# A change to a kernel

A Trainium2 kernel in Tile for eight cores. Each change is traced through the code before it is run; then its result is given, and at the end why.

## The inputs

From the reference program:

~~~python
kernel_name = 'mk_xattn_ffn_d1_seqx_r8_50bb1d'
~~~

The reference program's inputs, by name, type and shape, before any split over the cores:

~~~text
x: bfloat16 [64, 64, 256]
ctx_2048: bfloat16 [64, 64, 256]
L0_xattn_q_w: bfloat16 [256, 256]
L0_xattn_q_b: bfloat16 [256]
L0_xattn_k_w: bfloat16 [256, 256]
L0_xattn_k_b: bfloat16 [256]
L0_xattn_v_w: bfloat16 [256, 256]
L0_xattn_v_b: bfloat16 [256]
L0_xattn_k_img_w: bfloat16 [256, 256]
L0_xattn_k_img_b: bfloat16 [256]
L0_xattn_v_img_w: bfloat16 [256, 256]
L0_xattn_v_img_b: bfloat16 [256]
L0_xattn_o_w: bfloat16 [256, 256]
L0_xattn_o_b: bfloat16 [256]
L0_xattn_norm_q_w: bfloat16 [256]
L0_xattn_norm_k_w: bfloat16 [256]
L0_xattn_norm_k_img_w: bfloat16 [256]
L0_ffn_gate_w: bfloat16 [8, 256]
L0_ffn_w1: bfloat16 [8, 352, 256]
L0_ffn_w2: bfloat16 [8, 256, 176]
~~~

## The kernel

This version passes the check below.

~~~python
from contextlib import ExitStack
from concourse import mybir, bass
from concourse.replica_groups import get_cc_xor_peer_info
BF = mybir.dt.bfloat16
F16 = mybir.dt.float16
F32 = mybir.dt.float32
I32 = mybir.dt.int32
ACT = mybir.ActivationFunctionType
ALU = mybir.AluOpType
AX = mybir.AxisListType
ENG = mybir.EngineType
def input_shard_spec():
    cores = ("core_a", "core_b", "hbm")
    return {"x": (cores, None, None), "ctx_2048": (cores, None, None)}
class Plan:
    CAP = {"A": 6, "Y": 2}
    WARM_COLUMNS = 3600
    WINDOW = 3413
    IF_ENGINES = ("PE", "ACT", "DVE")
    def __init__(self):
        self.t = {}
    def add(self, name, eng, dur, deps, fn, alloc=None, free=None, boost=0, n=1, cols=0, gap=None):
        assert name not in self.t, name
        engs = dict(eng) if isinstance(eng, dict) else {eng: dur}
        self.t[name] = dict(name=name, engs=engs, dur=min(engs.values()), deps=list(deps), fn=fn, alloc=alloc, free=free, boost=boost, n=n, cols=cols, gap=gap or {}, i=len(self.t))
    def arrival(self, name, at):
        self.add(name, None, at, [], None)
    def lat(self, prod, cons, p_eng, c_eng):
        if p_eng is None:
            return 0
        if prod in self.t[cons]["gap"]:
            return self.t[cons]["gap"][prod]
        if p_eng == c_eng:
            return 60 if p_eng == "PE" else 130
        return {"PE": 200, "ACT": 190}.get(p_eng, 170)
    def order(self):
        t = self.t
        users = {n: [] for n in t}
        for n, k in t.items():
            for d in k["deps"]:
                users[d].append(n)
        path = {}
        def longest(n):
            if n not in path:
                path[n] = t[n]["dur"] + t[n]["boost"] + max([longest(u) + max(180, t[u]["gap"].get(n, 0)) for u in users[n]], default=0)
            return path[n]
        for n in t:
            longest(n)
        end, where, clock, out = {}, {}, {}, []
        for n, k in t.items():
            if None in k["engs"]:
                end[n], where[n] = k["dur"], None
        left = {n for n in t if n not in end}
        slots = {tag: [] for tag in self.CAP}
        held = {}
        while left:
            best = None
            for n in left:
                k = t[n]
                if any(d not in end for d in k["deps"]):
                    continue
                bank_at = 0
                if k["alloc"]:
                    rel = slots[k["alloc"]]
                    for j in range(k["n"]):
                        prev = len(rel) + j - self.CAP[k["alloc"]]
                        if prev >= 0:
                            if prev >= len(rel) or rel[prev] is None:
                                bank_at = None
                                break
                            bank_at = max(bank_at, rel[prev] + 170)
                    if bank_at is None:
                        continue
                pick = None
                if "IF" in k["engs"]:
                    at = max([clock[e] for e in self.IF_ENGINES] + [end[d] for d in k["deps"]])
                    pick = (at + k["dur"], at, "IF")
                for e, dur in k["engs"].items() if pick is None else ():
                    at = max([clock.get(e, 0), bank_at] + [end[d] + self.lat(d, n, where[d], e) for d in k["deps"]])
                    if pick is None or at + dur < pick[0]:
                        pick = (at + dur, at, e)
                fin, at, e = pick
                key = (at // 60, -path[n], k["i"])
                if best is None or key < best[0]:
                    best = (key, at, n, e, fin)
            if best is None:
                raise RuntimeError("plan is stuck: %s" % sorted(left)[:20])
            _, at, n, e, fin = best
            k = t[n]
            left.discard(n)
            end[n], where[n], clock[e] = fin, e, fin
            if e == "IF":
                for other in self.IF_ENGINES:
                    clock[other] = fin
            if k["alloc"]:
                held[n] = [(k["alloc"], len(slots[k["alloc"]]) + j) for j in range(k["n"])]
                slots[k["alloc"]] += [None] * k["n"]
            for owner in k["free"] or ():
                for tag, j in held[owner] if isinstance(owner, str) else [held[owner[0]][owner[1]]]:
                    slots[tag][j] = fin
            out.append((at, k["i"], n))
        out.sort()
        self.start = {n: at for at, _, n in out}
        self.where = where
        prev, recent, fill = 0, [], {}
        for at, _, n in out:
            k = t[n]
            if where[n] != "PE":
                continue
            if k["alloc"] and at < self.fill_until:
                now = sum(c for a, c in recent if a > at - self.WINDOW)
                want = -(-(self.WARM_COLUMNS - now) // 512)
                m = max(0, min(want, int((at - prev - 60) // 265)))
                if m:
                    fill[n] = m
                    recent.append((at, 512 * m))
            recent.append((at, k["cols"]))
            prev = end[n]
        return [(t[n], where[n], fill.get(n, 0)) for _, _, n in out]
def kernel(tc, ins, outs):
    nc = tc.nc
    V, S, G, T = nc.vector, nc.scalar, nc.gpsimd, nc.tensor
    with (
        tc.sbuf_pool(name="sb", bufs=1) as sb,
        tc.sbuf_pool(name="wk", bufs=8) as wk,
        tc.psum_pool(name="psA", bufs=6) as pa,
        tc.psum_pool(name="psY", bufs=2) as py,
        tc.manual_schedule(engines={ENG.PE, ENG.Activation, ENG.DVE, ENG.Pool, ENG.SP}),
    ):
        body(tc, nc, V, S, G, T, sb, wk, pa, py, ins, outs)
def body(tc, nc, V, S, G, T, sb, wk, pa, py, ins, outs):
    def bank(tag, dt=F32):
        ps = (pa if tag == "A" else py).tile([128, 512 if dt == F32 else 1024], dt, name="ps" + tag, tag=tag)
        if dt == F32:
            for _ in range(live.pop("fill", 0)):
                T.matmul(ps[:], ones[:, 0:128], ones[:], start=True, stop=True, skip_group_check=True)
        return ps
    live = {}
    def tile(shape, dt, name):
        return sb.tile(shape, dt, name=name)
    x_d = ins["x"][:, :, :].flatten_outer_dims().rearrange("(t p) d -> p t d", p=128)
    ctx_d = ins["ctx_2048"][:, :, :].flatten_outer_dims()
    w1v = ins["L0_ffn_w1"][:, :, :].flatten_outer_dims()
    x_sb = tile([128, 4, 256], BF, "x_sb")
    ctxT = tile([128, 2, 512], BF, "ctxT")
    wT = {n: tile([128, 2, 256], BF, "wT_" + n) for n in ["k_img", "q", "v_img", "o"]}
    w1T = [tile([128, 2, 1408], BF, f"w1T{i}") for i in range(2)]
    w2n = tile([128, 8, 2, 176], BF, "w2n")
    rowsA = tile([4, 256], BF, "rowsA")
    rowsB = tile([10, 256], BF, "rowsB")
    ident = tile([128, 128], BF, "ident")
    identh = tile([128, 128], F16, "identh")
    ones = tile([128, 512], BF, "ones")
    eps5 = tile([128, 1], F32, "eps5")
    eps6 = tile([128, 1], F32, "eps6")
    nhalf = tile([128, 1], F32, "nhalf")
    vblk = tile([128, 8, 8, 34], BF, "vblk")
    mask2 = tile([128, 2], F32, "mask2")
    S.preload_act_table_set("natural_log_exp_and_others")
    for h in range(2):
        S.dma_start(out=x_sb[:, 2 * h : 2 * h + 2], in_=x_d[:, 2 * h : 2 * h + 2])
    nc.sync.dma_start_transpose(out=ctxT[:], in_=ctx_d)
    for n in ["k_img", "q", "v_img", 0, "o", 1]:
        if n in wT:
            nc.sync.dma_start_transpose(out=wT[n][:], in_=ins[f"L0_xattn_{n}_w"][:, :])
        else:
            nc.sync.dma_start_transpose(out=w1T[n][:], in_=w1v[n * 1408 : (n + 1) * 1408, :])
    V.memset(ones[:], 1.0)
    V.memset(vblk[:], 0.0)
    V.memset(vblk[0:64, :, :, 32:33], 1.0)
    V.memset(vblk[64:128, :, :, 33:34], 1.0)
    V.memset(eps5[:], 1e-5)
    V.memset(eps6[:], 1e-6)
    V.memset(nhalf[:], -0.5)
    def row(dst, i, n):
        G.dma_start(out=dst[i : i + 1, :], in_=ins[f"L0_xattn_{n}"][:].rearrange("(o d) -> o d", o=1))
    one_g = tile([128, 128], BF, "one_g")
    m_a = tile([128, 2], F32, "m_a")
    G.memset(one_g[:], 1.0)
    G.affine_select(ident[:], one_g[:], [[-1, 128]], ALU.is_equal, 0.0, base=0, channel_multiplier=1)
    for i, n in enumerate(["k_img_b", "q_b", "norm_q_w", "norm_k_img_w"]):
        row(rowsA, i, n)
    for i, n in enumerate(["v_img_b", "o_b"]):
        row(rowsB, i, n)
    G.dma_start(out=rowsB[2:10, :], in_=ins["L0_ffn_gate_w"][:, :])
    G.dma_start(out=w2n[:], in_=ins["L0_ffn_w2"][:, :, :].rearrange("e (p c) i -> p e c i", c=2))
    for r in range(4):
        rg = slice(32 * r, 32 * r + 32)
        G.affine_select(m_a[rg], one_g[rg, 0:2], [[-16, 2]], ALU.is_ge, 0.0, base=0, channel_multiplier=1)
        G.affine_select(mask2[rg], m_a[rg], [[16, 2]], ALU.is_ge, 0.0, base=15, channel_multiplier=-1)
    G.tensor_copy(identh[:], ident[:])
    warm = bank("A")
    for _ in range(8):
        T.matmul(warm[:], ones[:, 0:128], ones[:], start=True, stop=True)
    st1 = tile([128, 4, 6], F32, "st1")
    mv1 = tile([128, 4, 2], F32, "mv1")
    rs1 = tile([128, 4], F32, "rs1")
    xn = tile([128, 4, 256], BF, "xn")
    xnT = tile([128, 2, 512], BF, "xnT")
    raw = {n: tile([128, 2, 512], BF, "raw_" + n) for n in "kq"}
    sq = {n: tile([128, 2, 512], BF, "sq_" + n) for n in "kq"}
    ln = {n: tile([128, 512], F32, "ln_" + n) for n in "kq"}
    rr = {n: tile([128, 512], BF, "rr_" + n) for n in "kq"}
    nT = {n: tile([128, 2, 512], BF, "nT_" + n) for n in "kq"}
    kblk = tile([128, 2, 8, 2, 64], BF, "kblk")
    hm = tile([128, 2, 2, 64], BF, "hm")
    vecA = tile([128, 2, 4], F32, "vecA")
    vecB = tile([128, 2, 10], BF, "vecB")
    wqk = tile([128, 2], F32, "wqk")
    ob = tile([1, 256], BF, "ob")
    pT = [[tile([128, 2, 2, 2, 64], BF, f"pT{h}{r}") for r in range(4)] for h in range(2)]
    rec = tile([128, 4, 8, 2], F32, "rec")
    at = [tile([128, 256], BF, f"at{t}") for t in range(4)]
    aT = [tile([128, 256], BF, f"aT{t}") for t in range(4)]
    st2 = [tile([128, 6], F32, f"st2{t}") for t in range(4)]
    mv2 = [tile([128, 2], F32, f"mv2{t}") for t in range(4)]
    rs2 = [tile([128, 1], F32, f"rs2{t}") for t in range(4)]
    nb2 = [tile([128, 1], F32, f"nb2{t}") for t in range(4)]
    h2 = [tile([128, 256], F16, f"h2{t}") for t in range(4)]
    x1 = tile([128, 4, 256], F32, "x1")
    h2T = tile([128, 2, 512], F16, "h2T")
    cmb = tile([128, 512], BF, "cmb")
    m8 = tile([128, 4, 8], F32, "m8")
    dd = tile([128, 4], F32, "dd")
    w2nd = tile([128, 4], F32, "w2nd")
    ca = tile([128, 4, 8], F32, "ca")
    cb = tile([128, 4, 8], F32, "cb")
    cw = tile([128, 4, 8, 16], BF, "cw")
    w2r = tile([128, 2, 11, 128], BF, "w2r")
    w1r = tile([128, 2, 2, 11, 128], BF, "w1r")
    w2T = tile([128, 11, 2, 128], BF, "w2T")
    every = tile([128, 4, 8, 256], BF, "every")
    o_t = [tile([128, 256], BF, f"o{t}") for t in range(4)]
    plan = Plan()
    stack = ExitStack()
    def copy(E, out, in_):
        (S.copy if E == "ACT" else V.tensor_copy)(out, in_)
    E256, E512, E128 = {"ACT": 264, "DVE": 335}, {"ACT": 478, "DVE": 600}, {"ACT": 158, "DVE": 200}
    def task(name, eng, dur, deps=(), **kw):
        def put(fn):
            plan.add(name, eng, dur, deps, fn, **kw)
            return fn
        return put
    plan.arrival("x0", 3500)
    plan.arrival("x1", 3900)
    plan.arrival("ctx", 3100)
    plan.arrival("wk", 4350)
    plan.arrival("wq", 5300)
    plan.arrival("wv", 6400)
    plan.arrival("wo", 11000)
    plan.arrival("w1a", 9700)
    plan.arrival("w1b", 13500)
    plan.arrival("w2n", 10500)
    plan.arrival("rowsA", 4400)
    plan.arrival("rowsB", 5600)
    plan.arrival("gateB", 6500)
    plan.arrival("pool0", 6300)
    @task("vecA_T", "PE", 60, ["rowsA"], alloc="Y")
    def _(E):
        live["vecA"] = bank("Y", BF)
        for c in range(2):
            T.transpose(live["vecA"][:, c * 4 : (c + 1) * 4], rowsA[:, c * 128 : (c + 1) * 128], ident[0:4, 0:4])
    @task("vecA", {"ACT": 75, "DVE": 75}, 75, ["vecA_T"], free=["vecA_T"])
    def _(E):
        copy(E, vecA[:], live["vecA"][:, 0:8])
    @task("wqk", "DVE", 71, ["vecA"])
    def _(E):
        V.scalar_tensor_tensor(out=wqk[:], in0=vecA[:, :, 2], scalar=0.25, in1=vecA[:, :, 3], op0=ALU.mult, op1=ALU.mult)
    @task("hm", "DVE", 290, ["wqk", "pool0"])
    def _(E):
        for m in range(2):
            V.tensor_scalar(hm[:, m], mask2[:].unsqueeze(2).to_broadcast([128, 2, 64]), wqk[:, m : m + 1], None, ALU.mult)
    @task("vecB_T", "PE", 80, ["gateB", "rowsB"], alloc="Y")
    def _(E):
        live["vecB"] = bank("Y", BF)
        for c in range(2):
            T.transpose(live["vecB"][:, c * 10 : (c + 1) * 10], rowsB[:, c * 128 : (c + 1) * 128], ident[0:10, 0:10])
    @task("vecB", {"ACT": 75, "DVE": 75}, 75, ["vecB_T"], free=["vecB_T"])
    def _(E):
        copy(E, vecB[:], live["vecB"][:, 0:20])
    @task("ob_mm", "PE", 400, ["vecB", "wo"], alloc="Y")
    def _(E):
        ps = live["ob"] = bank("Y")
        for c in range(2):
            T.matmul(ps[0:1, 0:256], vecB[:, c, 0:1], wT["o"][:, c, :], start=(c == 0), stop=False)
        T.matmul(ps[0:1, 0:256], ident[0:10, 1:2], rowsB[:, :], start=False, stop=True)
    @task("ob", E256, 0, ["ob_mm"], free=["ob_mm"])
    def _(E):
        copy(E, ob[:], live["ob"][0:1, 0:256])
    wv = wT["v_img"][:].rearrange("p c (g s d) -> p c s g d", s=2, d=16)
    HS = [slice(0, 256), slice(256, 512)]
    def scores_T(ps, col, h, r, j, first):
        i, m, b = j // 4, (j // 2) % 2, j % 2
        rg = slice(32 * r, 32 * r + 32)
        q0 = h * 256 + i * 128 + b * 64
        T.matmul(
            ps[:, col : col + 64], kblk[rg, m, 4 * h + 2 * i + b].rearrange("p s k -> p (s k)"), nT["q"][rg, m, q0 : q0 + 64],
            start=first, stop=True, skip_group_check=True, tile_position=(32 * r, 0),
        )
    for h in range(2):
        hs = HS[h]
        t0 = 2 * h
        for t in (t0, t0 + 1):
            @task(f"bn{t}", "DVE", 335, [f"x{h}"])
            def _(E, t=t):
                V.bn_stats(out=st1[:, t, :], in_=x_sb[:, t, :])
            @task(f"ag{t}", "DVE", 75, [f"bn{t}"])
            def _(E, t=t):
                V.bn_aggr(out=mv1[:, t, :], in_=st1[:, t, :])
            @task(f"xn{t}", "DVE", 256, [f"rs1{h}"])
            def _(E, t=t):
                V.tensor_scalar(xn[:, t, :], x_sb[:, t, :], mv1[:, t, 0:1], rs1[:, t : t + 1], ALU.subtract, ALU.mult)
        @task(f"rs1l{h}", "ACT", 190, [f"ag{t0}", f"ag{t0 + 1}"])
        def _(E, sl=slice(t0, t0 + 2)):
            S.activation(rs1[:, sl], mv1[:, sl, 1], ACT.Ln, bias=eps5[:])
        @task(f"rs1{h}", "ACT", 95, [f"rs1l{h}"])
        def _(E, sl=slice(t0, t0 + 2)):
            S.activation(rs1[:, sl], rs1[:, sl], ACT.Exp, scale=-0.5)
        @task(f"xT{h}", "PE", 270, [f"xn{t0}", f"xn{t0 + 1}"], alloc="A", cols=512)
        def _(E, h=h):
            ps = live["xT", h] = bank("A", BF)
            for i in range(2):
                for c in range(2):
                    T.transpose(ps[:, c * 256 + i * 128 : c * 256 + (i + 1) * 128], xn[:, 2 * h + i, c * 128 : (c + 1) * 128], ident[:])
        @task(f"xTe{h}", E512, 0, [f"xT{h}"], free=[f"xT{h}"])
        def _(E, h=h, hs=hs):
            copy(E, xnT[:, :, hs], live["xT", h][:, 0:512].rearrange("p (c q) -> p c q", c=2))
        for n in "kq":
            @task(f"{n}p{h}", "PE", 800, ["ctx", "wk", "rowsA"] if n == "k" else [f"xTe{h}", "wq", "rowsA"], alloc="Y", cols=1050)
            def _(E, n=n, h=h, hs=hs):
                src, w = (ctxT, wT["k_img"]) if n == "k" else (xnT, wT["q"])
                ps = live[n, h] = bank("Y")
                col = 0 if n == "k" else 1
                for m in range(2):
                    for c in range(2):
                        T.matmul(ps[:, m * 256 : (m + 1) * 256], w[:, c, m * 128 : (m + 1) * 128], src[:, c, hs], start=(c == 0), stop=False, skip_group_check=True)
                    T.matmul(ps[:, m * 256 : (m + 1) * 256], rowsA[:, m * 128 : (m + 1) * 128], ident[0:4, col : col + 1].to_broadcast([4, 256]), start=False, stop=True, skip_group_check=True)
            @task(f"{n}raw{h}", E512, 0, [f"{n}p{h}"], free=[f"{n}p{h}"])
            def _(E, n=n, h=h, hs=hs):
                copy(E, raw[n][:, :, hs], live[n, h][:].rearrange("p (m q) -> p m q", m=2))
            @task(f"{n}sq{h}", "DVE", 335, [f"{n}raw{h}"])
            def _(E, n=n, hs=hs):
                V.tensor_tensor(out=sq[n][:, :, hs], in0=raw[n][:, :, hs], in1=raw[n][:, :, hs], op=ALU.mult)
            @task(f"{n}ss{h}", "PE", 270, [f"{n}sq{h}"], alloc="Y", cols=512)
            def _(E, n=n, h=h, hs=hs):
                ps = live[n, h, "ss"] = bank("Y")
                for m in range(2):
                    T.matmul(ps[:, 0:256], ones[:, 0:128], sq[n][:, m, hs], start=(m == 0), stop=(m == 1))
            @task(f"{n}ln{h}", "ACT", 358, [f"{n}ss{h}"], free=[f"{n}ss{h}"])
            def _(E, n=n, h=h, hs=hs):
                S.activation(ln[n][:, hs], live[n, h, "ss"][:, 0:256], ACT.Ln, bias=eps6[:], scale=1.0 / 256)
            @task(f"{n}rr{h}", "ACT", 307, [f"{n}ln{h}"])
            def _(E, n=n, hs=hs):
                S.activation(rr[n][:, hs], ln[n][:, hs], ACT.Exp, scale=-0.5)
            @task(f"{n}n{h}", "DVE", 335, [f"{n}rr{h}"])
            def _(E, n=n, hs=hs):
                V.tensor_tensor(out=nT[n][:, :, hs], in0=raw[n][:, :, hs], in1=rr[n][:, hs].unsqueeze(1).to_broadcast([128, 2, 256]), op=ALU.mult)
        @task(f"vp{h}", "PE", 650, ["ctx", "wv"], alloc="A", cols=1500)
        def _(E, h=h):
            ps = live["v", h] = bank("A")
            for b4 in range(4):
                b = h * 4 + b4
                for c in range(2):
                    for s in range(2):
                        T.matmul(
                            ps[64 * s : 64 * s + 64, b4 * 128 : (b4 + 1) * 128], ctxT[:, c, b * 64 : (b + 1) * 64], wv[:, c, s, :, :],
                            start=(c == 0), stop=(c == 1), skip_group_check=True,
                        )
        for s in range(2):
            @task(f"ve{h}{s}", E512, 0, [f"vp{h}"] if s == 0 else [f"ve{h}0"], free=None if s == 0 else [f"vp{h}"])
            def _(E, h=h, s=s):
                vp = live["v", h][:].rearrange("p (b g d) -> p b g d", b=4, d=16)
                copy(E, vblk[64 * s : 64 * s + 64, h * 4 : h * 4 + 4, :, 16 * s : 16 * s + 16], vp[64 * s : 64 * s + 64])
    for h in range(2):
        for m in range(2):
            @task(f"kb{h}{m}", "DVE", 335, [f"kn{h}", "hm"])
            def _(E, h=h, m=m):
                V.tensor_tensor(
                    out=kblk[:, m, 4 * h : 4 * h + 4],
                    in0=nT["k"][:, m, HS[h]].rearrange("p (b k) -> p b k", k=64).unsqueeze(2).to_broadcast([128, 4, 2, 64]),
                    in1=hm[:, m].unsqueeze(1).to_broadcast([128, 4, 2, 64]), op=ALU.mult,
                )
        @task(f"st{h}", "PE", 900, [f"kb{h}0", f"kb{h}1", f"qn{h}"], alloc="A", n=4, cols=512)
        def _(E, h=h):
            st = live["st", h] = [bank("A") for _ in range(4)]
            for j in range(8):
                for r in range(4):
                    scores_T(st[r], j * 64, h, r, j, True)
        for r in range(4):
            @task(f"p{h}{r}", "ACT", 478, [f"st{h}"], free=[(f"st{h}", r)])
            def _(E, h=h, r=r):
                S.activation(pT[h][r][:].rearrange("p t m b q -> p (t m b q)"), live["st", h][r][:], ACT.Exp)
            @task(f"pv{h}{r}", "PE", 250, [f"p{h}{r}", f"ve{h}1"] + ([f"pv{h}{r - 1}"] if r else []), alloc=None if r else "A", n=2, cols=250)
            def _(E, h=h, r=r):
                if r == 0:
                    live["pv", h] = [bank("A"), bank("A")]
                for i in range(2):
                    for m in range(2):
                        for b in range(2):
                            G8 = m * 4 + r
                            T.matmul(
                                live["pv", h][i][64 * b : 64 * b + 64, G8 * 34 : G8 * 34 + 34], pT[h][r][:, i, m, b, :], vblk[:, 4 * h + 2 * i + b, G8, :],
                                start=True, stop=True, skip_group_check=True, tile_position=(0, 64 * b),
                            )
    for t in range(4):
        h = t // 2
        @task(f"at{t}", "DVE", 620, [f"pv{h}3"], free=[(f"pv{h}0", t % 2)])
        def _(E, t=t):
            nv = live["pv", t // 2][t % 2][:, 0:272].rearrange("p (g d) -> p g d", d=34)
            V.reciprocal(rec[:, t], nv[:, :, 32:34])
            V.tensor_tensor(
                out=at[t][:].rearrange("p (g s d) -> p g s d", g=8, s=2), in0=nv[:, :, 0:32].rearrange("p g (s d) -> p g s d", s=2),
                in1=rec[:, t].unsqueeze(3).to_broadcast([128, 8, 2, 16]), op=ALU.mult,
            )
        @task(f"aT{t}", "PE", 140, [f"at{t}"], alloc="A", cols=256)
        def _(E, t=t):
            ps = live["aT", t] = bank("A", BF)
            for c in range(2):
                T.transpose(ps[:, c * 128 : (c + 1) * 128], at[t][:, c * 128 : (c + 1) * 128], ident[:])
        @task(f"aTe{t}", E256, 0, [f"aT{t}"], free=[f"aT{t}"])
        def _(E, t=t):
            copy(E, aT[t][:], live["aT", t][:, 0:256])
        @task(f"or{t}", "PE", 270, [f"aT{t}", "ob"], alloc="A", cols=270)
        def _(E, t=t):
            ps = live["o", t] = bank("A")
            T.matmul(ps[:, 0:256], ident[:], x_sb[:, t, :], start=True, stop=False)
            T.matmul(ps[:, 0:256], ones[0:1, 0:128], ob[:], start=False, stop=False)
        @task(f"o{t}", "PE", 270, [f"aTe{t}", f"or{t}"], cols=512)
        def _(E, t=t):
            for c in range(2):
                T.matmul(live["o", t][:, 0:256], aT[t][:, c * 128 : (c + 1) * 128], wT["o"][:, c, :], start=False, stop=(c == 1))
        @task(f"bs{t}", "DVE", 331, [f"o{t}"])
        def _(E, t=t):
            V.bn_stats(out=st2[t][:], in_=live["o", t][:, 0:256])
        @task(f"ba{t}", "DVE", 75, [f"bs{t}"])
        def _(E, t=t):
            V.bn_aggr(out=mv2[t][:], in_=st2[t][:])
        if h == 0:
            @task(f"rl{t}", "ACT", 190, [f"ba{t}"])
            def _(E, t=t):
                S.activation(rs2[t][:], mv2[t][:, 1:2], ACT.Ln, bias=eps5[:])
            @task(f"rs{t}", "ACT", 95, [f"rl{t}"])
            def _(E, t=t):
                S.activation(rs2[t][:], rs2[t][:], ACT.Exp, scale=-0.5)
        else:
            @task(f"rl{t}", "DVE", 70, [f"ba{t}"])
            def _(E, t=t):
                V.tensor_scalar(rs2[t][:], mv2[t][:, 1:2], 1e-5, None, ALU.add)
            @task(f"rs{t}", "POOL", 505, [f"rl{t}"])
            def _(E, t=t):
                G.tensor_tensor(out=rs2[t][:], in0=rs2[t][:], in1=nhalf[:], op=ALU.pow)
        @task(f"nb{t}", "DVE", 70, [f"rs{t}"])
        def _(E, t=t):
            V.scalar_tensor_tensor(out=nb2[t][:], in0=mv2[t][:, 0:1], scalar=-1.0, in1=rs2[t][:], op0=ALU.mult, op1=ALU.mult)
        @task(f"h2{t}", "ACT", 451, [f"nb{t}"])
        def _(E, t=t):
            S.activation(h2[t][:], live["o", t][:, 0:256], ACT.Identity, bias=nb2[t][:], scale=rs2[t][:])
        @task(f"x1c{t}", E256, 0, [f"h2{t}"], free=[f"or{t}"])
        def _(E, t=t):
            copy(E, x1[:, t, :], live["o", t][:, 0:256])
        @task(f"hT{t}", "PE", 140, [f"h2{t}"], alloc="A", cols=256)
        def _(E, t=t):
            ps = live["hT", t] = bank("A", F16)
            for c in range(2):
                T.transpose(ps[:, c * 128 : (c + 1) * 128], h2[t][:, c * 128 : (c + 1) * 128], identh[:])
        @task(f"hTe{t}", E256, 0, [f"hT{t}"], free=[f"hT{t}"])
        def _(E, t=t):
            copy(E, h2T[:, :, t * 128 : (t + 1) * 128], live["hT", t][:, 0:256].rearrange("p (c q) -> p c q", c=2))
    @task("silu_set", "ACT", 1283, ["rs0", "rs1"] + [f"p{h}{r}" for h in range(2) for r in range(4)])
    def _(E):
        S.preload_act_table_set("silu_and_others")
    for h in range(2):
        sl = slice(2 * h, 2 * h + 2)
        @task(f"lg{h}", "PE", 80, [f"hTe{2 * h}", f"hTe{2 * h + 1}", "vecB"], alloc="A")
        def _(E, h=h):
            ps = live["lg", h] = bank("A")
            for i in range(2):
                t = h * 2 + i
                for c in range(2):
                    T.matmul(ps[:, i * 8 : i * 8 + 8], h2T[:, c, t * 128 : (t + 1) * 128], vecB[:, c, 2:10], start=(c == 0), stop=(c == 1), skip_group_check=True)
        @task(f"d{h}", "DVE", 350, [f"lg{h}"])
        def _(E, h=h, sl=sl):
            for i in range(2):
                V.max(out=m8[:, 2 * h + i, :], in_=live["lg", h][:, i * 8 : i * 8 + 8])
            V.tensor_tensor(out=dd[:, sl], in0=m8[:, sl, 0], in1=m8[:, sl, 1], op=ALU.subtract)
        @task(f"th{h}", "ACT", 95, [f"d{h}", "silu_set"])
        def _(E, sl=sl):
            S.activation(dd[:, sl], dd[:, sl], ACT.Tanh, scale=0.5)
        @task(f"cw{h}", "DVE", 850, [f"th{h}"], free=[f"lg{h}"])
        def _(E, h=h, sl=sl):
            lv = live["lg", h][:, 0:16].rearrange("p (i e) -> p i e", e=8)
            V.tensor_scalar(w2nd[:, sl], dd[:, sl], -0.5, 0.5, ALU.mult, ALU.add)
            V.tensor_tensor(out=cb[:, sl], in0=lv, in1=m8[:, sl, 0:1].to_broadcast([128, 2, 8]), op=ALU.is_ge)
            V.tensor_tensor(out=ca[:, sl], in0=lv, in1=m8[:, sl, 1:2].to_broadcast([128, 2, 8]), op=ALU.is_ge)
            V.tensor_tensor(out=cb[:, sl], in0=cb[:, sl], in1=dd[:, sl].unsqueeze(2).to_broadcast([128, 2, 8]), op=ALU.mult)
            V.tensor_tensor(out=ca[:, sl], in0=ca[:, sl], in1=w2nd[:, sl].unsqueeze(2).to_broadcast([128, 2, 8]), op=ALU.mult)
            V.tensor_tensor(
                out=cw[:, sl].rearrange("p i e j -> p (i e) j"), in0=ca[:, sl].rearrange("p i e -> p (i e)").unsqueeze(2).to_broadcast([128, 16, 16]),
                in1=cb[:, sl].rearrange("p i e -> p (i e)").unsqueeze(2).to_broadcast([128, 16, 16]), op=ALU.add,
            )
        @task(f"cT{h}", "PE", 140, [f"cw{h}"], alloc="A", cols=256)
        def _(E, h=h):
            ps = live["cT", h] = bank("A")
            for i in range(2):
                T.matmul(ps[:, i * 128 : (i + 1) * 128], cw[:, 2 * h + i].rearrange("p e j -> p (e j)"), ident[:], start=True, stop=True, skip_group_check=True)
        @task(f"cmb{h}", E256, 0, [f"cT{h}"], free=[f"cT{h}"])
        def _(E, h=h):
            copy(E, cmb[:, HS[h]], live["cT", h][:, 0:256])
    KR = [(0, 3), (3, 7), (7, 11)]
    for i, a in enumerate(("w1a", "w1b")):
        for j, (k0, k1) in enumerate(KR if i else [(0, 11)]):
            for c in range(2):
                for g in range(2):
                    @task(f"w1c{i}{j}{c}{g}", "POOL", 45 * (k1 - k0) + 160 if i else 710, [a])
                    def _(E, i=i, k0=k0, k1=k1, c=c, g=g):
                        G.tensor_copy(
                            w1r[:, c, g, k0:k1].rearrange("p k (e j) -> p k e j", j=16)[:, :, 4 * i : 4 * i + 4],
                            w1T[i][:, c].rearrange("p (e g k j) -> p g k e j", e=4, g=2, j=16)[:, g, k0:k1],
                        )
    for c in range(2):
        @task(f"w2c{c}", "POOL", 1296, ["w2n"])
        def _(E, c=c):
            G.tensor_copy(w2r[:, c].rearrange("p k (e j) -> p k e j", j=16), w2n[:, :, c].rearrange("p e (k j) -> p k e j", j=16))
    for k0 in (0, 4, 8):
        n = min(4, 11 - k0)
        @task(f"w2T{k0}", "PE", 140 * n, ["w2c0", "w2c1"], alloc="Y", cols=256 * n)
        def _(E, k0=k0, n=n):
            wp = live["w2", k0] = bank("Y", BF)
            for k in range(n):
                for c in range(2):
                    T.transpose(wp[:, k * 256 + c * 128 : k * 256 + (c + 1) * 128], w2r[:, c, k0 + k, :], ident[:])
        @task(f"w2e{k0}", {"ACT": 220 * n + 40, "DVE": 270 * n + 60}, 0, [f"w2T{k0}"], free=[f"w2T{k0}"])
        def _(E, k0=k0, n=n):
            copy(E, w2T[:, k0 : k0 + n].rearrange("p k c h -> p (k c h)"), live["w2", k0][:, 0 : n * 256])
    @task("open", "POOL", 1500, ["w1c1200", "w1c1201", "w1c1210", "w1c1211"])
    def _(E):
        live["cc"] = stack.enter_context(tc.collective(replica_groups=[list(range(8))], shared_outs=[every[:]], sems=4))
    for h in range(2):
        tok = HS[h]
        for k in range(11):
            kr = 0 if k < 3 else 1 if k < 7 else 2
            @task(f"gu{h}{k}", "PE", 525, [f"w1c1{kr}{c}{g}" for c in range(2) for g in range(2)] + [f"lg{h}"] + ([f"gu{h}{k - 1}"] if k else ["gu010", "check"] if h else []), alloc="A", cols=1024)
            def _(E, h=h, k=k, tok=tok):
                gu = live["gu", h, k] = bank("A")
                for g in range(2):
                    for c in range(2):
                        T.matmul(gu[:, g * 256 : (g + 1) * 256], w1r[:, c, g, k, :], h2T[:, c, tok], start=(c == 0), stop=(c == 1), skip_group_check=True)
            @task(f"sg{h}{k}", "ACT", 264, [f"gu{h}{k}", "silu_set"])
            def _(E, h=h, k=k):
                sg = live["sg", h, k] = wk.tile([128, 256], BF, name="sg")
                S.activation(sg[:], live["gu", h, k][:, 0:256], ACT.Silu)
            @task(f"a1{h}{k}", "DVE", 335, [f"sg{h}{k}"], free=[f"gu{h}{k}"])
            def _(E, h=h, k=k):
                a1 = live["a1", h, k] = wk.tile([128, 256], BF, name="a1")
                V.tensor_tensor(out=a1[:], in0=live["gu", h, k][:, 256:512], in1=live["sg", h, k][:], op=ALU.mult)
            @task(f"a2{h}{k}", {"DVE": 202, "POOL": 640}, 0, [f"a1{h}{k}", f"cmb{h}"])
            def _(E, h=h, k=k, tok=tok):
                a2 = live["a2", h, k] = wk.tile([128, 256], BF, name="a2")
                (G if E == "POOL" else V).tensor_tensor(out=a2[:], in0=live["a1", h, k][:], in1=cmb[:, tok], op=ALU.mult)
            for i in range(2):
                @task(f"y{h}{i}{k}", "PE", 131, [f"a2{h}{k}", f"w2e{k // 4 * 4}"] + ([f"y{h}{i}{k - 1}"] if k else [f"y{h}00"] if i else []), alloc=None if k else "Y", cols=256)
                def _(E, h=h, k=k, i=i):
                    if k == 0:
                        live["y", h, i] = bank("Y")
                    T.matmul(live["y", h, i][:, 0:256], live["a2", h, k][:, i * 128 : (i + 1) * 128], w2T[:, k].rearrange("p c h -> p h c"), start=(k == 0), stop=(k == 10))
        for i in range(2):
            t = h * 2 + i
            @task(f"res{t}", "DVE", 335, [f"y{h}{i}10", f"x1c{t}"], free=[f"y{h}{i}0"])
            def _(E, h=h, i=i, t=t):
                V.tensor_tensor(out=o_t[t][:], in0=live["y", h, i][:, 0:256], in1=x1[:, t, :], op=ALU.add)
            @task(f"send{t}", "POOL", 1250, [f"res{t}", "open", "check"] + ([f"send{t - 1}"] if t else []), gap={f"send{t - 1}": 1300})
            def _(E, t=t):
                cc = live["cc"]
                for arm in tc.SwitchCoreId(engines=[ENG.Pool], n=128):
                    r = arm.logical % 8
                    if r:
                        to = get_cc_xor_peer_info(arm.logical, r)
                        cc.remote_dma(every[:, t, r, :], o_t[t][:], remote_sem=cc.sems[t], pid=to.peer_pid, routing_id=to.peer_routing_id, dma_engine_mask=to.peer_dma_mask)
                    else:
                        if t == 0:
                            cc.wait_entry_barrier(synchronizes=[every[:]])
                        total = sum(get_cc_xor_peer_info(arm.logical + s, s).peer_dma_mask.bit_count() for s in range(1, 8))
                        cc.wait_inc(cc.sems[t], total, acquire=[every[:, t, :, :]])
    REC_MAX, REC_MIN = 1e25, 1e-30
    ext = tile([128, 2], F32, "ext")
    bad = tile([128, 2], BF, "bad")
    flag = tile([1, 1], I32, "flag")
    @task("ext", "DVE", 440, ["at0", "at1", "at2", "at3"])
    def _(E):
        rv = rec[:].rearrange("p t g s -> p (t g s)")
        V.tensor_reduce(out=ext[:, 0:1], in_=rv, axis=AX.X, op=ALU.max)
        V.tensor_reduce(out=ext[:, 1:2], in_=rv, axis=AX.X, op=ALU.min)
        V.tensor_scalar(bad[:, 0:1], ext[:, 0:1], REC_MAX, None, ALU.is_gt)
        V.tensor_scalar(bad[:, 1:2], ext[:, 1:2], REC_MIN, None, ALU.is_lt)
    @task("flag_mm", "PE", 60, ["ext"], alloc="A")
    def _(E):
        live["flag"] = bank("A")
        for i in range(2):
            T.matmul(live["flag"][0:1, 0:1], bad[:, i : i + 1], ones[:, 0:1], start=(i == 0), stop=(i == 1))
    @task("flag", "DVE", 75, ["flag_mm"], free=["flag_mm"])
    def _(E):
        V.tensor_copy(flag[:], live["flag"][0:1, 0:1])
    def redo():
        f = lambda name, E="ACT": plan.t[name]["fn"](E)
        nmax = tile([128, 4, 2, 2], BF, "nmax")
        nmT = tile([16, 128], BF, "nmT")
        sel = tile([16, 4, 2, 128], BF, "sel")
        V.tensor_copy(sel[:].rearrange("p r m (s q) -> p (r m s) q", s=2), ident[0:16, 0:16].unsqueeze(2).to_broadcast([16, 16, 64]))
        for t in range(4):
            h, i = t // 2, t % 2
            for r in range(4):
                rg = slice(32 * r, 32 * r + 32)
                ps = bank("A")
                for m in range(2):
                    for b in range(2):
                        q0 = t * 128 + b * 64
                        T.matmul(
                            ps[64 * b : 64 * b + 64, m * 128 : (m + 1) * 128], nT["q"][rg, m, q0 : q0 + 64], kblk[rg, m, 2 * t + b].rearrange("p s k -> p (s k)"),
                            start=True, stop=True, skip_group_check=True, tile_position=(32 * r, 64 * b),
                        )
                V.tensor_reduce(out=nmax[:, r], in_=ps[:, 0:256].rearrange("p (m s k) -> p m s k", s=2, k=64), axis=AX.X, op=ALU.max, negate=True)
            ps = bank("A", BF)
            T.transpose(ps[0:16, 0:128], nmax[:].rearrange("p r m s -> p (r m s)"), ident[:])
            S.copy(nmT[:], ps[0:16, 0:128])
            for r in range(4):
                ps = bank("A")
                for m in range(2):
                    T.matmul(ps[:, m * 128 : (m + 1) * 128], sel[:, r, m, :], nmT[:], start=True, stop=False, skip_group_check=True)
                    for b in range(2):
                        scores_T(ps, m * 128 + b * 64, h, r, i * 4 + m * 2 + b, False)
                S.activation(pT[h][r][:, i].rearrange("p m b q -> p (m b q)"), ps[:, 0:256], ACT.Exp)
        for h in range(2):
            for r in range(4):
                f(f"pv{h}{r}")
            for t in (2 * h, 2 * h + 1):
                f(f"at{t}")
                f(f"aT{t}")
                f(f"aTe{t}")
                f(f"or{t}")
                f(f"o{t}")
                f(f"bs{t}")
                f(f"ba{t}")
                S.activation(rs2[t][:], mv2[t][:, 1:2], ACT.Ln, bias=eps5[:])
                S.activation(rs2[t][:], rs2[t][:], ACT.Exp, scale=-0.5)
                for n in ("nb", "h2", "x1c", "hT", "hTe"):
                    f(f"{n}{t}")
        for h in range(2):
            for n in ("lg", "d", "th", "cw", "cT", "cmb"):
                f(f"{n}{h}")
        for k in range(11):
            for n in ("gu", "sg", "a1", "a2"):
                f(f"{n}0{k}", "DVE")
            for i in range(2):
                f(f"y0{i}{k}")
        f("res0")
        f("res1")
    @task("check", "IF", 700, ["flag", "res0", "res1", "cmb1"] + [f"{n}{t}" for n in ("x1c", "hTe") for t in range(4)])
    def _(E):
        value = nc.values_load(flag[:], engines=(ENG.PE, ENG.Activation, ENG.DVE), min_val=0, max_val=256)
        with tc.If(value != 0):
            redo()
    plan.fill_until = 21000
    with stack:
        for k, where, fill in plan.order():
            live["fill"] = fill
            k["fn"](where)
    out_v = outs[0][:, :, :].flatten_outer_dims().rearrange("(r t p) d -> t p r d", p=128, t=4)
    for arm in tc.SwitchCoreId(engines=[ENG.SP], n=128):
        if arm.logical % 8 == 0:
            for t in range(4):
                nc.sync.dma_start(out=out_v[t][:, 0, :], in_=o_t[t][:])
                nc.sync.dma_start(out=out_v[t][:, 1:8, :], in_=every[:, t, 1:8, :])
~~~

## The check

Each version is built for the chip and then run in the instruction-level simulator with its race detector on. The run must end, and the outputs must be finite and agree with the reference within bounds. A version can fail by a data race, a semaphore race, a deadlock, NaN or inf, wrong values, a read of memory that it has not written, or a refusal by the build. The simulator fills memory that was never written with NaN and refuses most reads of bytes that still belong to an earlier tile. Tile gives a tile its slot at its first write; tiles of one tag take their slots in the order in which the code first writes them, while other ready work may be reordered; a deadlock over slots is found when the kernel is built. The race detector takes semaphore waits and drains, with what follows from them, as order. Queue order serves between TensorE's matmuls and transposes, except in the row-tile case below; on another engine it does not order a compute instruction's write after an earlier compute instruction's read, whatever the distance. It also counts as data races, when nothing orders them, two engines on one PSUM bank and 32-partition quadrant, reads included; two matmuls from different row tiles of one tiling mode into one bank and quadrant; and two Pool instructions in which different Q7 cores both read or both write the same 16 partitions, the cores being counted from each operand's start partition. A wait on an engine's compute instruction covers its earlier compute instructions. Most reads of SBUF or PSUM bytes last written under another tensor's name are refused, padding included.

## Change 1, to the kernel above

~~~diff
--- before.py
+++ after.py
@@ -581,7 +581,7 @@
                             cc.wait_entry_barrier(synchronizes=[every[:]])
                         total = sum(get_cc_xor_peer_info(arm.logical + s, s).peer_dma_mask.bit_count() for s in range(1, 8))
                         cc.wait_inc(cc.sems[t], total, acquire=[every[:, t, :, :]])
-    REC_MAX, REC_MIN = 1e25, 1e-30
+    REC_MAX, REC_MIN = 1e-25, 1e-30
     ext = tile([128, 2], F32, "ext")
     bad = tile([128, 2], BF, "bad")
     flag = tile([1, 1], I32, "flag")
~~~

### Trace

1. The diff has one hunk. `REC_MAX, REC_MIN = 1e25, 1e-30` becomes `1e-25, 1e-30`. It touches one immediate, in `V.tensor_scalar(bad[:, 0:1], ext[:, 0:1], REC_MAX, None, ALU.is_gt)`. No buffer, tag, shape, semaphore or slot changes. The instruction stream is otherwise the same, so plan order and slot assignment are the same.

2. What value does the flag take? `rec` is the reciprocal of the softmax denominators, which are sums of 64 exponentials. With ordinary scores it lies far above 1e-25. Each partition's `ext[:, 0:1]` exceeds the limit, so `bad[:, 0:1]` is 1.0 on 128 partitions. `ext[:, 1:2] < 1e-30` stays false. `flag_mm` sums 128 + 0 = 128, exact in fp32, and `V.tensor_copy(flag[:], ...)` makes int32 128. This is within `max_val=256`. So `tc.If(value != 0)` is taken on every core and `redo()` runs, where before it was skipped.

3. Does the fallback meet stale state? `check` depends on `flag`, `res0`, `res1`, `cmb1`, all `x1c` and all `hTe`. `gu10` and each `send` depend on `check`. So `o_t`, `h2T`, `cmb` and `x1` may be rewritten before the h=1 expert work and the sends. The `live` entries that `redo` replaces have no later user outside it, since the h=1 `gu`, `sg`, `a1`, `a2`, `y` are created after `check`. This closes.

4. Are the new reads written? `sel` is filled whole from `ident[0:16, 0:16]`: 4*2*2 = 16 groups of 64. `nmax` receives r = 0..3, four columns each. `nmT` gets 16 rows. `kblk`, `nT`, `vblk`, `x_sb`, `ob` still hold the main path's data. This closes.

5. Is the arithmetic right? For t=0, r=0, the product with `nT["q"]` stationary puts query 64b+q on partitions and (m, s, k) on columns. The negated maximum lands at row 4r+2m+s of `nmT`. `sel[:, r, m, :]` selects that row for output partition 64s+k. For t=3, i=1, h=1, `kblk[..., 2*t + b]` is 6+b, equal to `4*h+2*i+b` in `scores_T`. The same rounded maximum is subtracted from numerator and denominator, so its bf16 rounding cancels. Values close as sound if the accumulation lands.

6. Accumulation flags: for m=0 the `sel` matmul has `start=True`, then two `scores_T` with `first=False` add on columns 0..127. The m=1 `start=True` clears the bank's bits, but m=0 has no further matmul. This closes for the flags.

7. Are these matmuls ordered? First product: each r takes its own `bank("A")`, and its two b positions use different output quadrants. No row tiles mix there.

8. Second product: one `ps` per r takes `T.matmul(ps[:, m * 128 : ...], sel[:, r, m, :], nmT[:], start=True, ...)` and then `scores_T(ps, ...)`. The first contracts partitions 0..15 into 128 output partitions with no `tile_position`. The second contracts 32 partitions at `rg` with `tile_position=(32 * r, 0)`, also into 128 partitions. A position left unnamed follows the operands, as `vp` shows by writing `ps[64 * s : ...]` without one. K=16 fits one 32-row strip at row 0, which would give a 32x128 tile at (0, 0), the same mode as `scores_T`.

9. For r=0 both are row tile 0, so queue order serves. For r=1 the `sel` matmul is at row 0 and `scores_T` at row 32, in the same bank and all four quadrants, with the same columns. The Trainium skill's PSUM page says different row tiles may not access one bank at once and that software must synchronise them. No other-engine step stands between the two, and TensorE pairs get queue order only. r=2 and r=3 repeat it. The main path avoids this by giving each r its own `st[r]`, and its K=4, K=10 or K=1 additions pair with K=128 matmuls, another mode, or, the two K=4 ones of a bank, with each other on the same row tile 0.

10. The rest of `redo`: `pv` uses full K at (0, 64b); `at` through `hTe` are repeats. `rs2` uses ScalarE in place of Pool, and `a2` is forced to DVE. The Silu/Exp table switches are costs under loads placed by the build. No further fault appears.

11. The forecast: the fallback is certain to run, its values look right, and the first fault met is the unordered pair of row tiles in one bank at t=0, r=1. The remaining doubt is whether the K=16 matmul counts as a 32-row tile or as the full array; the printed lines do not show the builder's choice of size.

Verdict before the run: it fails with a data race (chance of passing: 36 in 100).

### Result

The version failed with a data race.

~~~text
concourse.bass_interp.WorkerRaceCondition: Worker process crashed during simulation: 1 (exit code 1), 2 (exit code 1), 3 (exit code 1), 4 (exit code 1), 5 (exit code 1), 6 (exit code 1), 7 (exit code 1), 8 (exit code 1)
Worker 1 raised bass_rust.PsumBankConflict: PSUM bank conflict (core 0): PE WRITE(psA_938) and the earlier PE WRITE(psA_938) both use PSUM bank 2, partitions 0-31, and nothing orders them: the earlier instruction is PE instruction #764 and engine PE is only synchronized with PE instructions through #750. PSUM collision: two Tensor Engine matmuls from different row tiles (stationary operands at SBUF partitions 0 and 32, tiling mode 32x128) write the same PSUM bank quadrant (partitions 0-127 and 0-127) without ordering. The PE array runs different row tiles of one tiling mode concurrently; on tr [cut]
Prior Instruction I-939 :  PE Matmult out=[dt.float32@psA_938_set:[[512, 128], [1, 128]]] in=[dt.bfloat16@nmT_900_set:[[128, 16], [1, 128]], dt.bfloat16@sel_901_set+256:[[1024, 16], [1, 128]]] start_tensor_calc=True stop_tensor_calc=False tile_size=(32, 128) tile_position=(0, 0) ldweights=False  layer=timed_kernel
Current Instruction I-940 :  PE Matmult out=[dt.float32@psA_938_set:[[512, 128], [1, 64]]] in=[dt.bfloat16@nT_q_188_set+32768:[[1024, 32], [1, 64]], dt.bfloat16@kblk_189_set+65536:[[2048, 32], [1, 128]]] start_tensor_calc=False stop_tensor_calc=True tile_size=(32, 128) tile_position=(32, 0) ldweights=False  layer=timed_kernel
Prior Instruction Traceback:
File "kernel.py", line 130, in kernel
body(tc, nc, V, S, G, T, sb, wk, pa, py, ins, outs)
File "kernel.py", line 666, in body
k["fn"](where)
File "kernel.py", line 661, in _
redo()
File "kernel.py", line 628, in redo
T.matmul(p
~~~

## Trying a fix

Step 9 found this. Prior I-939 is the `sel` matmul, K=16 at (0, 0); current I-940 is `scores_T` at (32, 0), r=1; both are 32x128 on bank 2, with PE ordered only through #750. Zero-padding K to 128 puts `sel` in full-array mode for every r.

~~~diff
--- before.py
+++ after.py
@@ -604,7 +604,8 @@
         f = lambda name, E="ACT": plan.t[name]["fn"](E)
         nmax = tile([128, 4, 2, 2], BF, "nmax")
-        nmT = tile([16, 128], BF, "nmT")
-        sel = tile([16, 4, 2, 128], BF, "sel")
-        V.tensor_copy(sel[:].rearrange("p r m (s q) -> p (r m s) q", s=2), ident[0:16, 0:16].unsqueeze(2).to_broadcast([16, 16, 64]))
+        nmT = tile([128, 128], BF, "nmT")
+        sel = tile([128, 4, 2, 128], BF, "sel")
+        V.memset(nmT[:], 0.0)
+        V.tensor_copy(sel[:].rearrange("p r m (s q) -> p (r m s) q", s=2), ident[:, 0:16].unsqueeze(2).to_broadcast([128, 16, 64]))
         for t in range(4):
             h, i = t // 2, t % 2
@@ -622,5 +623,5 @@
             ps = bank("A", BF)
             T.transpose(ps[0:16, 0:128], nmax[:].rearrange("p r m s -> p (r m s)"), ident[:])
-            S.copy(nmT[:], ps[0:16, 0:128])
+            S.copy(nmT[0:16, :], ps[0:16, 0:128])
             for r in range(4):
                 ps = bank("A")
~~~

The selection matmul becomes a 128-row one, so each second-product bank holds only one row tile of the 32x128 mode. Rows 16 to 127 of `ident[:, 0:16]` are zero and `nmT` is zeroed there, so values stay the same. Bytes per partition do not grow. The remaining risks are the detector's view of a full-array matmul beside row tile 32r, and a later fault in the rest of `redo()`, which has not yet run. Chance of passing: 84 in 100.

The patched version passed the check.

The run confirms that the pair in the message was the fault and that the rest of `redo()` passes the check; the patched version was not run on a chip. The patch cures the fault and keeps `REC_MAX` at 1e-25. It gives up placing the `sel` product in one 32-row strip: its 128-row operands span the array, 112 rows of them zeros.

## Why change 1 failed

The deciding rule, stated by the Trainium skill's PSUM page, is that different row tiles of one tiling mode may not write one bank and 32-partition quadrant at the same time; software must order them, and queue order does not. The full-array matmul of the patch is of another mode than the row tile that follows it, and there the check takes queue order as enough. The code of `redo()` also stands in the passing kernel, where the 1e25 limit kept the branch untaken.

A chip would be harmed: the PSUM page measured error 1004 at four or more fp32 columns per matmul, and these write 128 and 64.

The trace in hindsight. The forecast was right. Step 9 decided it, after step 8 inferred that a K=16 matmul fits a 32x128 tile at row 0. Step 8 rested on a guess about the builder's choice of tile, and the message's tile size settles the doubt left open in step 11.

Step 10 is false in one phrase, "`rs2` uses ScalarE in place of Pool". That holds only for t=2 and t=3; for t=0 and t=1 the main path already computes `rs` on ACT.

Step 2's taken branch is confirmed, since the blamed matmuls are inside `redo()`. Step 5's values agree with the patched version passing; the failing version stopped before its values were compared.

To carry over. When a threshold change makes a previously untaken branch run, check every matmul pair inside it that writes one PSUM bank and quadrant with nothing but queue order between the two. Take each one's row tile from its input operands' start partition, and, for plain bf16 matmuls like these, its tiling mode from their height together with the number of output partitions: in one mode, such as 32x128 here, a short operand at partition 0 is a different row tile from one at partition 32.
